# Ordering PE's last-group probability transposes against the residual read of the attention PSUM banks in the pipeline's drain trips

A Trainium2 kernel in raw Bass, reviewed for correctness before it was run.

## The reference

~~~python
import numpy as np
import jax
import jax.numpy as jnp
def _softmax(x, axis=-1):
    return jax.nn.softmax(x, axis=axis)
def _gelu(x):
    return jax.nn.gelu(x, approximate=True)
def _silu(x):
    return jax.nn.silu(x)
def _sigmoid(x):
    return jax.nn.sigmoid(x)
def _layernorm(x, axis=-1, eps=1e-05):
    m = jnp.mean(x, axis=axis, keepdims=True)
    v = jnp.var(x, axis=axis, keepdims=True)
    return (x - m) / jnp.sqrt(v + eps)
def _scatter_add(tgt, idx, src, axis=0):
    return tgt.at[idx].add(src)
def _segment_sum(src, seg, n):
    return jax.ops.segment_sum(src, seg, n)
kernel_name = 'mk_adj_seq_d1_adj_r2_2232e3'
def setup_inputs(seed: int=0):
    np.random.seed(seed)
    _w = jnp.asarray
    def _rec_inputs():
        import jax
        import jax.numpy as jnp
        _gk = jax.random.key(seed)
        x = -0.0005207 + 1.001 * jax.random.normal(jax.random.fold_in(_gk, 1), (64, 128, 256), jnp.float32)
        _a = jax.random.bernoulli(jax.random.fold_in(_gk, 2), 0.0625, (64, 128, 128))
        _a = jnp.logical_or(_a, jnp.swapaxes(_a, -1, -2))
        _a = jnp.logical_or(_a, jnp.eye(128, dtype=bool))
        adj = _a.astype(jnp.int32)
        return (x, adj)
    x, adj = _rec_inputs()
    def _L0_gnn_setup():
        import jax, jax.numpy as jnp
        import numpy as np
        B, S, D, H = (2, 1024, 256, 8)
        HD = D // H
        EPS = 1e-05
        def _ln(x, g, b):
            mu = jnp.mean(x, axis=-1, keepdims=True)
            var = jnp.mean((x - mu) ** 2, axis=-1, keepdims=True)
            return (x - mu) * jax.lax.rsqrt(var + EPS) * g + b
        key = jax.random.key(seed)
        ks = jax.random.split(key, 16)
        x = jax.random.normal(ks[0], (B, S, D), dtype=jnp.float32)
        adj = jax.random.randint(ks[1], (B, S, S), 0, 2, dtype=jnp.int32)
        adj = adj.at[:, jnp.arange(S), jnp.arange(S)].set(1)
        edge_attr = jax.random.normal(ks[2], (B, S, S), dtype=jnp.float32)
        sc = 1.0 / np.sqrt(D)
        p = lambda k, shp: jax.random.normal(k, shp, dtype=jnp.float32) * sc
        return {'x': x, 'adj_matrix': adj, 'edge_attr_matrix': edge_attr, 'ln1_g': jnp.ones((D,)), 'ln1_b': jnp.zeros((D,)), 'ln2_g': jnp.ones((D,)), 'ln2_b': jnp.zeros((D,)), 'wq': p(ks[3], (D, D)), 'bq': jnp.zeros((D,)), 'wk': p(ks[4], (D, D)), 'bk': jnp.zeros((D,)), 'wv': p(ks[5], (D, D)), 'bv': jnp.zeros((D,)), 'wo': p(ks[6], (D, D)), 'bo': jnp.zeros((D,)), 'w1': p(ks[7], (D, 4 * D)), 'b1': jnp.zeros((4 * D,)), 'w2': p(ks[8], (4 * D, D)), 'b2': jnp.zeros((D,))}
    _L0_gnn_all = _L0_gnn_setup()
    _L0_gnn_in = {k: v for k, v in _L0_gnn_all.items() if k in ('ln1_g', 'ln1_b', 'ln2_g', 'ln2_b', 'wq', 'bq', 'wk', 'bk', 'wv', 'bv', 'wo', 'bo', 'w1', 'b1', 'w2', 'b2')}
    del _L0_gnn_all
    return {'x': x, 'adj': adj, 'L0_gnn_ln1_g': _L0_gnn_in['ln1_g'], 'L0_gnn_ln1_b': _L0_gnn_in['ln1_b'], 'L0_gnn_ln2_g': _L0_gnn_in['ln2_g'], 'L0_gnn_ln2_b': _L0_gnn_in['ln2_b'], 'L0_gnn_wq': _L0_gnn_in['wq'], 'L0_gnn_bq': _L0_gnn_in['bq'], 'L0_gnn_wk': _L0_gnn_in['wk'], 'L0_gnn_bk': _L0_gnn_in['bk'], 'L0_gnn_wv': _L0_gnn_in['wv'], 'L0_gnn_bv': _L0_gnn_in['bv'], 'L0_gnn_wo': _L0_gnn_in['wo'], 'L0_gnn_bo': _L0_gnn_in['bo'], 'L0_gnn_w1': _L0_gnn_in['w1'], 'L0_gnn_b1': _L0_gnn_in['b1'], 'L0_gnn_w2': _L0_gnn_in['w2'], 'L0_gnn_b2': _L0_gnn_in['b2']}
def reference(x, adj, L0_gnn_ln1_g, L0_gnn_ln1_b, L0_gnn_ln2_g, L0_gnn_ln2_b, L0_gnn_wq, L0_gnn_bq, L0_gnn_wk, L0_gnn_bk, L0_gnn_wv, L0_gnn_bv, L0_gnn_wo, L0_gnn_bo, L0_gnn_w1, L0_gnn_b1, L0_gnn_w2, L0_gnn_b2):
    import jax
    import jax.numpy as jnp
    def _L0_gnn_ref(x, adj_matrix, edge_attr_matrix, ln1_g, ln1_b, ln2_g, ln2_b, wq, bq, wk, bk, wv, bv, wo, bo, w1, b1, w2, b2):
        import jax, jax.numpy as jnp
        import numpy as np
        B, S, D, H = (2, 1024, 256, 8)
        HD = D // H
        EPS = 1e-05
        def _ln(x, g, b):
            mu = jnp.mean(x, axis=-1, keepdims=True)
            var = jnp.mean((x - mu) ** 2, axis=-1, keepdims=True)
            return (x - mu) * jax.lax.rsqrt(var + EPS) * g + b
        b, s, d = x.shape
        residual = x
        nx = _ln(x, ln1_g, ln1_b)
        q = (nx @ wq + bq).reshape(b, s, H, HD).transpose(0, 2, 1, 3)
        k = (nx @ wk + bk).reshape(b, s, H, HD).transpose(0, 2, 1, 3)
        v = (nx @ wv + bv).reshape(b, s, H, HD).transpose(0, 2, 1, 3)
        adjf = adj_matrix.astype(jnp.float32)
        bias = jnp.where(adj_matrix > 0, 0.1 * edge_attr_matrix * adjf, -jnp.inf)[:, None]
        scores = jnp.einsum('bhqd,bhkd->bhqk', q, k) / np.sqrt(HD) + bias
        attn = jax.nn.softmax(scores, axis=-1)
        out = jnp.einsum('bhqk,bhkd->bhqd', attn, v)
        out = out.transpose(0, 2, 1, 3).reshape(b, s, d)
        x1 = residual + (out @ wo + bo)
        n2 = _ln(x1, ln2_g, ln2_b)
        mlp = jax.nn.gelu(n2 @ w1 + b1, approximate=False) @ w2 + b2
        return x1 + mlp
    x = _L0_gnn_ref(x, adj, adj, L0_gnn_ln1_g, L0_gnn_ln1_b, L0_gnn_ln2_g, L0_gnn_ln2_b, L0_gnn_wq, L0_gnn_bq, L0_gnn_wk, L0_gnn_bk, L0_gnn_wv, L0_gnn_bv, L0_gnn_wo, L0_gnn_bo, L0_gnn_w1, L0_gnn_b1, L0_gnn_w2, L0_gnn_b2)
    return x
_drawn_inputs = setup_inputs
def setup_inputs(seed=0):
    import zlib
    import numpy as np
    out = dict(_drawn_inputs(seed))
    spreads = {'L0_gnn_ln1_g': (1.0, 0.2),
     'L0_gnn_ln1_b': (0.0, 0.1),
     'L0_gnn_ln2_g': (1.0, 0.2),
     'L0_gnn_ln2_b': (0.0, 0.1),
     'L0_gnn_bq': (0.0, 0.267),
     'L0_gnn_bk': (0.0, 0.8),
     'L0_gnn_bv': (0.0, 0.1),
     'L0_gnn_bo': (0.0, 0.1),
     'L0_gnn_b1': (0.0, 0.1),
     'L0_gnn_b2': (0.0, 0.1)}
    factors = {}
    for name, (base, spread) in spreads.items():
        noise = np.random.default_rng([zlib.crc32(name.encode()), seed]).standard_normal(out[name].shape)
        drawn = base * np.exp(spread * noise) if base else spread * noise
        out[name] = jnp.asarray(drawn.astype(out[name].dtype))
    for name, factor in factors.items():
        out[name] = (out[name] * factor).astype(out[name].dtype)
    return out
~~~

## The kernel before

This version failed with a data race:

~~~text
PsumBankConflict: PSUM bank conflict (core 0): PE WRITE(att) and the earlier DVE READ(att) both use PSUM bank 2, partitions 0-31, and nothing orders them: the earlier instruction is DVE instruction #2229 and engine PE is only synchronized with DVE instructions through #2228. Two engines may not access one 2048-byte PSUM bank within the same 32-partition quadrant at the same time, reads included and whether or not their bytes overlap (here partitions 0-127 on DVE and 0-127 on PE): the bank is one single-ported RAM per partition and the hardware does not arbitrate. On trn2 the NEFF runs to completion and NRT reports TRAINIUM_NC_ERROR_TYPE_PSUM_COLLISION (NRT_EXEC_COMPLETED_WITH_ERR, code 1004), a colliding read can return corrupted data and a colliding Activation or DVE write is mostly dropped; measured for every pairing of a PE write, an Activation read or write and a DVE read or write in one block, clean across quadrants and across banks. Order the two with a semaphore wait, or put them on different banks. (neuron-cc's scheduler fences such pairs, in a pass concourse does not run; Tile serializes the accesses to each PSUM bank.)
Prior Instruction I-4139 : DVE TensorTensor out=[dt.float32@x1_set+512:[[1024, 128], [1, 256]]] in=[dt.float32@att_set+1280:[[2048, 128], [1, 256]], dt.float32@x_bo_set+512:[[1024, 128], [1, 256]]] op=AluOpType.add  update:S[d_x1]+=2
[cut]
~~~

~~~python
from contextlib import ExitStack
import concourse.bass as bass
from concourse import mybir
ALU = mybir.AluOpType
ACT = mybir.ActivationFunctionType
F32 = mybir.dt.float32
F32R = mybir.dt.float32r
I32 = mybir.dt.int32
P = 128
D = 256
DC = D // P
NH = 8
HD = D // NH
HC = P // HD
FF = 4 * D
FC = FF // P
GG = 4
T = GG * P
HB = 4
EPS = 1e-5
SCALE = float(HD) ** -0.5
MASKED = 1e30
UNIT = 8
def gnn_layer(nc, x, adj, ln1_g, ln1_b, ln2_g, ln2_b, wq, bq, wk, bk, wv, bv, wo, bo, w1, b1, w2, b2, out):
    NG = x.shape[0] // GG
    xs = x.rearrange("b s d -> (b s) d")
    adjs = adj.rearrange("b s t -> (b s) t")
    outs = out.rearrange("b s d -> (b s) d")
    ROWS = T // UNIT
    with ExitStack() as ctx:
        def sb(name, shape, dt=F32):
            return ctx.enter_context(nc.sbuf_tensor(name, shape, dt))
        def sem(name):
            return ctx.enter_context(nc.semaphore(name))
        raw = {n: sb(f"{n}_raw", [P, s[0], s[1]]) for n, s in
               dict(wq=(DC, D), wk=(DC, D), wv=(DC, D), wo=(DC, D), w1=(DC, FF), w2=(FC, D)).items()}
        hi = {n: sb(f"{n}_hi", list(t.shape), F32R) for n, t in raw.items()}
        lo = {n: sb(f"{n}_lo", list(t.shape), F32R) for n, t in raw.items()}
        ln_cols = sb("ln_cols", [P, 4, DC])
        bias_in = sb("bias_in", [P, 3 * DC + FC])
        bias_col = sb("bias_col", [P, 3 * DC + FC])
        bq_scaled = sb("bq_scaled", [P, DC])
        bo_row = sb("bo_row", [P, D])
        b2_row = sb("b2_row", [P, D])
        ident = sb("ident", [P, P])
        eps_t = sb("eps_t", [P, GG])
        mhalf = sb("mhalf", [P, GG])
        x_in = sb("x_in", [P, GG, D])
        adj_in = sb("adj_in", [P, GG, P], I32)
        adj_m = sb("adj_m", [P, GG, P])
        adj_e = sb("adj_e", [P, GG, P])
        edge_bias = sb("edge_bias", [P, GG, P])
        st1 = sb("st1", [P, GG, 6])
        mv1 = sb("mv1", [P, GG, 2])
        ve1 = sb("ve1", [P, GG])
        rs1 = sb("rs1", [P, GG])
        nx = sb("nx", [P, GG, D])
        nxT_hi = sb("nxT_hi", [P, DC, T], F32R)
        nxT_lo = sb("nxT_lo", [P, DC, T], F32R)
        qT = sb("qT", [P, DC, T])
        kT = sb("kT", [P, DC, T])
        v = sb("v", [P, GG, D])
        x_bo = sb("x_bo", [P, GG, D])
        sneg = sb("sneg", [P, NH, P])
        mneg = sb("mneg", [P, NH])
        prob = sb("prob", [P, 2, NH, P])
        lsum = sb("lsum", [P, NH])
        rinv = sb("rinv", [P, NH])
        r_wide = sb("r_wide", [P, D])
        probT = sb("probT", [P, NH, P])
        rT = sb("rT", [P, DC, P])
        oT = sb("oT", [P, DC, P])
        oT_hi = sb("oT_hi", [P, DC, P], F32R)
        oT_lo = sb("oT_lo", [P, DC, P], F32R)
        x1 = sb("x1", [P, GG, D])
        st2 = sb("st2", [P, GG, 6])
        mv2 = sb("mv2", [P, GG, 2])
        ve2 = sb("ve2", [P, GG])
        rs2 = sb("rs2", [P, GG])
        n2 = sb("n2", [P, GG, D])
        x1_b2 = sb("x1_b2", [P, 2 * GG * D])
        n2T_hi = sb("n2T_hi", [P, DC, T], F32R)
        n2T_lo = sb("n2T_lo", [P, DC, T], F32R)
        h = sb("h", [P, 2, T])
        h_hi = sb("h_hi", [P, HB, T], F32R)
        h_lo = sb("h_lo", [P, HB, T], F32R)
        y = sb("y", [P, GG, D])
        att = ctx.enter_context(nc.psum_tensor("att", [P, 4, 512], F32))
        step = ctx.enter_context(nc.psum_tensor("step", [P, 2, 512], F32))
        mlp = ctx.enter_context(nc.psum_tensor("mlp", [P, 2, 512], F32))
        dma_small, dma_qkv, dma_rest = sem("dma_small"), sem("dma_qkv"), sem("dma_rest")
        d_alone, sp_alone, p_alone = sem("d_alone"), sem("sp_alone"), sem("p_alone")
        dma_x, dma_adj, dma_out = sem("dma_x"), sem("dma_adj"), sem("dma_out")
        p_ident, p_const = sem("p_ident"), sem("p_const")
        a_whi, d_wlo = sem("a_whi"), sem("d_wlo")
        s_bcol, d_bcol, s_bo, d_bo = sem("s_bcol"), sem("d_bcol"), sem("s_bo"), sem("d_bo")
        d_st1, d_mv1, p_ve1, p_rs1, d_nx = sem("d_st1"), sem("d_mv1"), sem("p_ve1"), sem("p_rs1"), sem("d_nx")
        s_nxT, a_nxT, d_nxT = sem("s_nxT"), sem("a_nxT"), sem("d_nxT")
        s_qk, a_qk, s_v, d_v = sem("s_qk"), sem("a_qk"), sem("s_v"), sem("d_v")
        d_adj, d_bias, p_xbo = sem("d_adj"), sem("d_bias"), sem("p_xbo")
        s_score, d_score, a_prob = sem("s_score"), sem("d_score"), sem("a_prob")
        s_probT, a_probT, d_probT = sem("s_probT"), sem("a_probT"), sem("d_probT")
        d_rinv, d_rwide, s_rT, a_rT = sem("d_rinv"), sem("d_rwide"), sem("s_rT"), sem("a_rT")
        s_oT, d_oT, a_oThi, d_oTlo = sem("s_oT"), sem("d_oT"), sem("a_oThi"), sem("d_oTlo")
        s_proj, d_x1, d_st2, d_mv2 = sem("s_proj"), sem("d_x1"), sem("d_st2"), sem("d_mv2")
        p_ve2, p_rs2, d_n2, p_x1b2 = sem("p_ve2"), sem("p_rs2"), sem("d_n2"), sem("p_x1b2")
        s_n2T, a_n2T, d_n2T = sem("s_n2T"), sem("a_n2T"), sem("d_n2T")
        s_up, a_h, d_hhi, d_hlo, s_down, d_y = (sem("s_up"), sem("a_h"), sem("d_hhi"), sem("d_hlo"),
                                                sem("s_down"), sem("d_y"))
        PER = UNIT // GG
        HALF = UNIT // DC
        def wait(eng, semaphore, value):
            if not isinstance(value, int) or value > 0:
                eng.wait_ge(semaphore, value)
        def split_product(psum, w, n_from, n_to, a_hi, a_lo, k, first, last, skip=False):
            for t, (l, r) in enumerate(((lo[w], a_hi), (hi[w], a_lo), (hi[w], a_hi))):
                mm = nc.tensor.matmul(psum, l[:, k, n_from:n_to], r, start=first and t == 0, stop=last and t == 2)
            return mm
        def split_product_rows(psum, a_hi, a_lo, w, k, first, last, skip=False):
            for t, (l, r) in enumerate(((a_hi, lo[w]), (a_lo, hi[w]), (a_hi, hi[w]))):
                mm = nc.tensor.matmul(psum, l, r[:, k, :], start=first and t == 0, stop=last and t == 2,
                                      skip_group_check=skip)
            return mm
        block = ctx.enter_context(nc.Block())
        FIRST, LAST = 3, NG - 2
        def pipeline(eng, body):
            for i in range(FIRST):
                body(UNIT * i, lambda k: 0 <= i + k < NG)
            with eng.Fori(UNIT * FIRST, UNIT * LAST + 1, UNIT) as base:
                body(base, lambda k: True)
            for i in range(LAST + 1, NG + 2):
                body(UNIT * i, lambda k: 0 <= i + k < NG)
        @block.sync
        def _(sp):
            def load_x(g):
                sp.dma_start(x_in[:, :, :], xs[bass.ds(g * ROWS, T), :].rearrange("(j p) d -> p j d", p=P)).then_inc(dma_x, 16)
            def load_adj(g):
                sp.dma_start(adj_in[:, :, :], adjs[bass.ds(g * ROWS, T), :].rearrange("(j p) d -> p j d", p=P)).then_inc(dma_adj, 16)
            load_x(0)
            with nc.allow_non_contiguous_dma(reason="vectors onto partitions, once"):
                for n, vec in enumerate((ln1_g, ln1_b, ln2_g, ln2_b)):
                    sp.dma_start(ln_cols[:, n, :], vec.rearrange("(k p) -> p k", p=P)).then_inc(dma_small, 16)
                for n, vec in enumerate((bq, bk, bv, b1)):
                    k = vec.shape[0] // P
                    sp.dma_start(bias_in[:, DC * n:DC * n + k], vec.rearrange("(k p) -> p k", p=P)).then_inc(dma_small, 16)
            for dst, vec in ((bo_row, bo), (b2_row, b2)):
                sp.dma_start(dst[:, :], vec.rearrange("(a d) -> a d", a=1).to_broadcast([P, D])).then_inc(dma_small, 16)
            for n, w in (("wq", wq), ("wk", wk), ("wv", wv)):
                sp.dma_start(raw[n][:, :, :], w.rearrange("(k p) n -> p k n", p=P)).then_inc(dma_qkv, 16)
            load_adj(0)
            for n, w in (("wo", wo), ("w1", w1), ("w2", w2)):
                sp.dma_start(raw[n][:, :, :], w.rearrange("(k p) n -> p k n", p=P)).then_inc(dma_rest, 16)
            def body(base, has):
                if has(1):
                    sp.wait_ge(d_nx, base + UNIT)
                    sp.wait_ge(p_xbo, base + UNIT)
                    sp.sem_inc(sp_alone, 1)
                    load_x(base + UNIT)
                    sp.wait_ge(d_bias, base + UNIT)
                    sp.sem_inc(sp_alone, 1)
                    load_adj(base + UNIT)
                if has(-2):
                    sp.wait_ge(d_y, base - UNIT)
                    sp.sem_inc(sp_alone, 1)
                    sp.dma_start(outs[bass.ds((base - 2 * UNIT) * ROWS, T), :].rearrange("(j p) d -> p j d", p=P),
                                 y[:, :, :]).then_inc(dma_out, 16)
            pipeline(sp, body)
            sp.wait_ge(dma_out, 16 * NG)
        @block.gpsimd
        def _(pool):
            pool.memset(ident[:, :], 0.0).then_inc(p_const, 1)
            pool.memset(eps_t[:, :], EPS).then_inc(p_const, 1)
            pool.memset(mhalf[:, :], -0.5).then_inc(p_const, 1)
            pool.wait_ge(p_const, 3)
            pool.affine_select(out=ident[:, :], in_=ident[:, :], compare_op=ALU.not_equal, fill=1.0, base=0,
                               pattern=[[-1, P]], channel_multiplier=1).then_inc(p_ident, 1)
            def rstd(mv, ve, rs, js, d_mv, p_ve, p_rs, at, inc):
                j0, j1 = js
                pool.wait_ge(d_mv, at)
                pool.tensor_tensor(ve[:, j0:j1], mv[:, j0:j1, 1], eps_t[:, j0:j1], ALU.add).then_inc(p_ve, inc)
                pool.wait_ge(p_ve, at)
                pool.tensor_tensor(rs[:, j0:j1], ve[:, j0:j1], mhalf[:, j0:j1], ALU.pow).then_inc(p_rs, inc)
            def add_bo(ga, j):
                wait(pool, d_x1, ga - UNIT + PER * (j + 1))
                pool.wait_ge(dma_x, 2 * ga + 16)
                pool.tensor_tensor(x_bo[:, j, :], x_in[:, j, :], bo_row[:, :], ALU.add).then_inc(p_xbo, PER)
            def add_b2(g, j):
                pool.wait_ge(d_x1, g + PER * (j + 1))
                wait(pool, d_y, g - UNIT)
                pool.sem_inc(p_alone, 1)
                pool.tensor_tensor(x1_b2[:, bass.ds(((g // UNIT) % 2) * (GG * D) + j * D, D)], x1[:, j, :],
                                   b2_row[:, :], ALU.add).then_inc(p_x1b2, PER)
            def rstd2(g, j):
                rstd(mv2, ve2, rs2, (j, j + 1), d_mv2, p_ve2, p_rs2, g + PER * (j + 1), PER)
            rstd(mv1, ve1, rs1, (0, GG), d_mv1, p_ve1, p_rs1, UNIT, UNIT)
            pool.wait_ge(d_bo, 1)
            for j in range(GG):
                add_bo(0, j)
            def body(base, has):
                if has(-1):
                    rstd2(base - UNIT, 3)
                    if has(0):
                        add_bo(base, 3)
                    add_b2(base - UNIT, 3)
                if has(0):
                    rstd2(base, 0)
                if has(1):
                    rstd(mv1, ve1, rs1, (0, GG), d_mv1, p_ve1, p_rs1, base + 2 * UNIT, UNIT)
                    add_bo(base + UNIT, 0)
                if has(0):
                    rstd2(base, 1)
                    add_b2(base, 0)
                    add_b2(base, 1)
                if has(1):
                    add_bo(base + UNIT, 1)
                if has(0):
                    rstd2(base, 2)
                    add_b2(base, 2)
                if has(1):
                    add_bo(base + UNIT, 2)
            pipeline(pool, body)
        @block.tensor
        def _(pe):
            pe.wait_ge(dma_small, 160)
            pe.wait_ge(dma_qkv, 48)
            pe.wait_ge(dma_rest, 48)
            col = 0
            for n, ln_b, chunks in (("wq", 1, DC), ("wk", 1, DC), ("wv", 1, DC), ("w1", 3, FC)):
                for m in range(chunks):
                    for k in range(DC):
                        mm = nc.tensor.matmul(att[:, 0, col:col + 1], raw[n][:, k, m * P:(m + 1) * P],
                                              ln_cols[:, ln_b, k:k + 1], start=(k == 0), stop=(k == DC - 1))
                    col += 1
            mm.then_inc(s_bcol, 1)
            pe.wait_ge(d_bcol, 1)
            for k in range(DC):
                mm = nc.tensor.matmul(att[:, 1, 0:D], bias_col[:, 2 * DC + k:2 * DC + k + 1].to_broadcast([P, P]),
                                      raw["wo"][:, k, :], start=(k == 0), stop=(k == DC - 1))
            mm.then_inc(s_bo, 1)
            pe.wait_ge(p_ident, 1)
            def nx_transpose(ga, k, freed=None):
                if freed is not None:
                    pe.wait_ge(a_h, freed)
                if k == 0:
                    pe.wait_ge(d_nx, ga + UNIT)
                for j in range(GG):
                    mm = nc.tensor.transpose(step[:, k, j * P:(j + 1) * P], nx[:, j, k * P:(k + 1) * P], ident[:, :])
                mm.then_inc(s_nxT, HALF)
            def project_qk(ga, m):
                if m == 0:
                    pe.wait_ge(d_nxT, ga + UNIT)
                if m >= 2:
                    pe.wait_ge(a_qk, ga + PER * (m - 1))
                w, c0 = ("wq", "wk")[m % 2], (m // 2) * P
                for k in range(DC):
                    mm = split_product(step[:, m % 2, :], w, c0, c0 + P, nxT_hi[:, k, :], nxT_lo[:, k, :], k,
                                       k == 0, k == DC - 1)
                mm.then_inc(s_qk, PER)
            def project_v(g, j):
                if j == 3:
                    pe.wait_ge(a_rT, g + PER * 2)
                to = att[:, 2 if j == 3 else 3, D:2 * D]
                for k in range(DC):
                    mm = split_product_rows(to, nxT_hi[:, k, j * P:(j + 1) * P],
                                            nxT_lo[:, k, j * P:(j + 1) * P], "wv", k, k == 0, k == DC - 1)
                mm.then_inc(s_v, PER)
            def scores(g, j):
                wait(pe, d_x1, g + PER * (j - 1))
                for hh in range(NH):
                    if j == 0 and hh % HC == 0:
                        pe.wait_ge(a_qk, g + 2 * PER * (hh // HC + 1))
                    r0 = (hh % HC) * HD
                    mm = nc.tensor.matmul(att[:, hh % 4, (hh // 4) * P:(hh // 4 + 1) * P],
                                          qT[r0:r0 + HD, hh // HC, j * P:(j + 1) * P],
                                          kT[r0:r0 + HD, hh // HC, j * P:(j + 1) * P], start=True, stop=True,
                                          tile_position=(r0, 0))
                mm.then_inc(s_score, PER)
            def prob_transpose(g, j, others):
                if others is not None:
                    pe.wait_ge(d_score, others)
                for half in range(2):
                    pe.wait_ge(a_prob, g + PER * j + half + 1)
                    for i in range(4):
                        mm = nc.tensor.transpose(att[:, half, i * P:(i + 1) * P], prob[:, j % 2, 4 * half + i, :],
                                                 ident[:, :])
                    mm.then_inc(s_probT, 1)
                pe.wait_ge(d_rwide, g + PER * (j + 1))
                for c in range(DC):
                    mm = nc.tensor.transpose(att[:, 2, c * P:(c + 1) * P], r_wide[:, c * P:(c + 1) * P], ident[:, :])
                mm.then_inc(s_rT, PER)
            def weigh_values(g, j, last_v):
                pe.wait_ge(d_v, last_v)
                pe.wait_ge(a_probT, g + PER * (j + 1))
                pe.wait_ge(d_probT, g + PER * (j + 1))
                for hh in range(NH):
                    p0 = (hh % HC) * HD
                    mm = nc.tensor.matmul(att[p0:p0 + HD, 3, (hh // HC) * P:(hh // HC + 1) * P],
                                          v[:, j, hh * HD:(hh + 1) * HD], probT[:, hh, :], start=True, stop=True,
                                          tile_position=(0, p0))
                mm.then_inc(s_oT, PER)
            def project_out(g, j):
                pe.wait_ge(a_rT, g + PER * (j + 1))
                pe.wait_ge(d_oTlo, g + PER * (j + 1))
                for k in range(DC):
                    mm = split_product_rows(att[:, 2, D:2 * D], oT_hi[:, k, :], oT_lo[:, k, :], "wo", k,
                                            k == 0, k == DC - 1)
                mm.then_inc(s_proj, PER)
            def n2_transpose(gc, k, freed):
                if freed is not None:
                    pe.wait_ge(a_h, freed)
                if k == 0:
                    pe.wait_ge(d_n2, gc + UNIT)
                for j in range(GG):
                    mm = nc.tensor.transpose(step[:, k, j * P:(j + 1) * P], n2[:, j, k * P:(k + 1) * P], ident[:, :])
                mm.then_inc(s_n2T, HALF)
            def mlp_up(gc, c, projected=None):
                if c == 0:
                    pe.wait_ge(d_n2T, gc + UNIT)
                if c in (2, 3, 4, 7):
                    pe.wait_ge(a_h, gc + c - 1)
                if projected is not None:
                    pe.wait_ge(a_qk, projected)
                for k in range(DC):
                    mm = split_product(step[:, c % 2, :], "w1", c * P, (c + 1) * P, n2T_hi[:, k, :], n2T_lo[:, k, :], k,
                                       k == 0, k == DC - 1)
                mm.then_inc(s_up, 1)
            def mlp_down(gc, c):
                if c == 0:
                    wait(pe, d_y, gc)
                pe.wait_ge(d_hlo, gc + c + 1)
                for j in range(GG):
                    mm = split_product_rows(mlp[:, j // 2, (j % 2) * D:(j % 2 + 1) * D],
                                            h_hi[:, c % HB, j * P:(j + 1) * P], h_lo[:, c % HB, j * P:(j + 1) * P],
                                            "w2", c, c == 0 and j % 2 == 0, c == FC - 1, skip=True)
                mm.then_inc(s_down, 1)
            pe.wait_ge(d_wlo, 3)
            for k in range(DC):
                nx_transpose(0, k)
            for m in range(2 * DC):
                project_qk(0, m)
            pe.wait_ge(d_wlo, 6)
            pe.wait_ge(d_bo, 1)
            def body(base, has):
                before, ahead, two_ago = base - UNIT, base + UNIT, base - 2 * UNIT
                def after_scores(j):
                    return base + PER * (j + 1) if has(0) else None
                if has(0):
                    scores(base, 0)
                if has(-2):
                    mlp_up(two_ago, 5, base + UNIT if has(0) else None)
                    mlp_up(two_ago, 6)
                if has(-1):
                    prob_transpose(before, 3, after_scores(0))
                if has(-2):
                    mlp_down(two_ago, 3)
                if has(0):
                    if not has(-1):
                        pe.wait_ge(d_score, base + PER)
                    project_v(base, 0)
                if has(-1):
                    weigh_values(before, 3, base + PER if has(0) else base)
                if has(-2):
                    mlp_down(two_ago, 4)
                if has(-1):
                    project_out(before, 3)
                if has(-2):
                    mlp_up(two_ago, 7)
                if has(0):
                    if not has(-1):
                        pe.wait_ge(d_v, base + PER)
                    scores(base, 1)
                if has(-2):
                    mlp_down(two_ago, 5)
                if has(-1):
                    for k in range(DC):
                        n2_transpose(before, k, base - 2 * UNIT + 7 + k if has(-2) else None)
                if has(0):
                    prob_transpose(base, 0, after_scores(1))
                if has(-2):
                    mlp_down(two_ago, 6)
                if has(0):
                    project_v(base, 1)
                    weigh_values(base, 0, base + 2 * PER)
                if has(-2):
                    mlp_down(two_ago, 7)
                if has(-1):
                    mlp_up(before, 0)
                if has(0):
                    project_out(base, 0)
                if has(-1):
                    mlp_up(before, 1)
                if has(0):
                    scores(base, 2)
                if has(-1):
                    mlp_up(before, 2)
                    mlp_up(before, 3)
                if has(0):
                    prob_transpose(base, 1, after_scores(2))
                if has(-1):
                    mlp_down(before, 0)
                if has(0):
                    project_v(base, 3)
                    project_v(base, 2)
                    weigh_values(base, 1, base + UNIT)
                if has(-1):
                    mlp_down(before, 1)
                if has(0):
                    project_out(base, 1)
                if has(-1):
                    mlp_up(before, 4)
                if has(0):
                    scores(base, 3)
                if has(1):
                    nx_transpose(ahead, 0, before + 5 if has(-1) else None)
                    nx_transpose(ahead, 1)
                if has(-1):
                    mlp_down(before, 2)
                if has(0):
                    prob_transpose(base, 2, after_scores(3))
                if has(1):
                    project_qk(ahead, 0)
                if has(0):
                    weigh_values(base, 2, base + UNIT)
                if has(1):
                    project_qk(ahead, 1)
                if has(0):
                    project_out(base, 2)
                if has(1):
                    project_qk(ahead, 2)
                    project_qk(ahead, 3)
            pipeline(pe, body)
        @block.scalar
        def _(act):
            act.wait_ge(dma_small, 160)
            act.wait_ge(dma_qkv, 48)
            for n in ("wq", "wk", "wv"):
                for k in range(DC):
                    w = act.activation(hi[n][:, k, :], raw[n][:, k, :], ACT.Identity, scale=ln_cols[:, 0, k:k + 1])
                w.then_inc(a_whi, 1)
            act.wait_ge(dma_rest, 48)
            act.copy(hi["wo"][:, :, :], raw["wo"][:, :, :]).then_inc(a_whi, 1)
            for k in range(DC):
                w = act.activation(hi["w1"][:, k, :], raw["w1"][:, k, :], ACT.Identity, scale=ln_cols[:, 2, k:k + 1])
            w.then_inc(a_whi, 1)
            act.copy(hi["w2"][:, :, :], raw["w2"][:, :, :]).then_inc(a_whi, 1)
            def nxT_high(ga, k):
                act.wait_ge(s_nxT, ga + HALF * (k + 1))
                act.copy(nxT_hi[:, k, :], step[:, k, :]).then_inc(a_nxT, HALF)
            def qk_out(ga, m):
                act.wait_ge(s_qk, ga + PER * (m + 1))
                c = m // 2
                if m % 2 == 0:
                    i = act.activation(qT[:, c, :], step[:, 0, :], ACT.Identity, bias=bq_scaled[:, c:c + 1], scale=SCALE)
                else:
                    i = act.activation(kT[:, c, :], step[:, 1, :], ACT.Identity, bias=bias_col[:, DC + c:DC + c + 1])
                i.then_inc(a_qk, PER)
            def n2T_high(gc, k):
                act.wait_ge(s_n2T, gc + HALF * (k + 1))
                act.copy(n2T_hi[:, k, :], step[:, k, :]).then_inc(a_n2T, HALF)
            def gelu(gc, c):
                act.wait_ge(s_up, gc + c + 1)
                if c >= 2:
                    act.wait_ge(d_hlo, gc + c - 1)
                act.activation(h[:, c % 2, :], step[:, c % 2, :], ACT.Gelu,
                               bias=bias_col[:, 3 * DC + c:3 * DC + c + 1]).then_inc(a_h, 1)
            def softmax(g, j):
                for half in range(2):
                    act.wait_ge(d_score, g + PER * j + half + 1)
                    for hh in range(4 * half, 4 * half + 4):
                        i = act.activation(prob[:, j % 2, hh, :], sneg[:, hh, :], ACT.Exp, bias=mneg[:, hh:hh + 1],
                                           scale=-1.0, accum_out=lsum[:, hh:hh + 1])
                    i.then_inc(a_prob, 1)
            def probT_out(g, j):
                act.wait_ge(s_probT, g + PER * j + 1)
                act.copy(probT[:, 0:4, :], att[:, 0, :].rearrange("p (h q) -> p h q", h=4)).then_inc(a_probT, PER)
            def rT_out(g, j):
                act.wait_ge(s_rT, g + PER * (j + 1))
                act.copy(rT[:, :, :], att[:, 2, 0:D].rearrange("p (c q) -> p c q", c=DC)).then_inc(a_rT, PER)
            def oT_high(g, j):
                act.wait_ge(d_oT, g + PER * (j + 1))
                act.copy(oT_hi[:, :, :], oT[:, :, :]).then_inc(a_oThi, PER)
            act.wait_ge(d_bcol, 2)
            for k in range(DC):
                nxT_high(0, k)
            for m in range(2 * DC):
                qk_out(0, m)
            def body(base, has):
                before, ahead, two_ago = base - UNIT, base + UNIT, base - 2 * UNIT
                if has(0):
                    softmax(base, 0)
                if has(-1):
                    probT_out(before, 3)
                    rT_out(before, 3)
                if has(-2):
                    gelu(two_ago, 5)
                if has(-1):
                    oT_high(before, 3)
                if has(-2):
                    gelu(two_ago, 6)
                    gelu(two_ago, 7)
                if has(0):
                    softmax(base, 1)
                    probT_out(base, 0)
                if has(-1):
                    n2T_high(before, 0)
                    n2T_high(before, 1)
                if has(0):
                    rT_out(base, 0)
                    oT_high(base, 0)
                if has(-1):
                    gelu(before, 0)
                    gelu(before, 1)
                if has(0):
                    softmax(base, 2)
                    probT_out(base, 1)
                    rT_out(base, 1)
                if has(-1):
                    gelu(before, 2)
                if has(0):
                    oT_high(base, 1)
                if has(-1):
                    gelu(before, 3)
                    gelu(before, 4)
                if has(1):
                    nxT_high(ahead, 0)
                    nxT_high(ahead, 1)
                if has(0):
                    softmax(base, 3)
                    probT_out(base, 2)
                    rT_out(base, 2)
                if has(1):
                    qk_out(ahead, 0)
                if has(0):
                    oT_high(base, 2)
                if has(1):
                    qk_out(ahead, 1)
                    qk_out(ahead, 2)
                    qk_out(ahead, 3)
            pipeline(act, body)
        @block.vector
        def _(dve):
            def low(out_, full, high):
                return dve.tensor_tensor(out_, full, high.bitcast(F32), ALU.subtract)
            def ln_stats(src, st, mv, js, d_st, d_mv, at, inc):
                for j in js:
                    i = dve.bn_stats(st[:, j, :], src[:, j, :])
                i.then_inc(d_st, inc)
                dve.wait_ge(d_st, at)
                dve.sem_inc(d_alone, 1)
                for j in js:
                    i = dve.bn_aggr(mv[:, j, :], st[:, j, :])
                i.then_inc(d_mv, inc)
            def ln1_stats(ga):
                dve.wait_ge(dma_x, 2 * ga + 16)
                ln_stats(x_in, st1, mv1, range(GG), d_st1, d_mv1, ga + UNIT, UNIT)
            def ln1_apply(ga):
                dve.wait_ge(p_rs1, ga + UNIT)
                for j in range(GG):
                    i = dve.tensor_scalar(nx[:, j, :], x_in[:, j, :], mv1[:, j, 0:1], rs1[:, j:j + 1],
                                          ALU.subtract, ALU.mult)
                i.then_inc(d_nx, UNIT)
            def nxT_low(ga, k):
                dve.wait_ge(a_nxT, ga + HALF * (k + 1))
                low(nxT_lo[:, k, :], step[:, k, :], nxT_hi[:, k, :]).then_inc(d_nxT, HALF)
            def v_out(g, j):
                dve.wait_ge(s_v, g + PER * ((0, 1, 3, 2)[j] + 1))
                dve.tensor_copy(v[:, j, :], att[:, 2 if j == 3 else 3, D:2 * D]).then_inc(d_v, PER)
            def edges(ga):
                dve.wait_ge(dma_adj, 2 * ga + 16)
                dve.tensor_scalar(adj_m[:, :, :], adj_in[:, :, :], 0.0, 1.0, ALU.is_gt, ALU.subtract).then_inc(d_adj, HALF)
                dve.scalar_tensor_tensor(out=adj_e[:, :, :], in0=adj_in[:, :, :], scalar=0.1, in1=adj_in[:, :, :],
                                         op0=ALU.mult, op1=ALU.mult).then_inc(d_adj, HALF)
                dve.wait_ge(d_adj, ga + UNIT)
                dve.scalar_tensor_tensor(out=edge_bias[:, :, :], in0=adj_m[:, :, :], scalar=MASKED, in1=adj_e[:, :, :],
                                         op0=ALU.mult, op1=ALU.add).then_inc(d_bias, UNIT)
            def score_max(g, j):
                if j == 0:
                    dve.wait_ge(d_bias, g + UNIT)
                dve.wait_ge(s_score, g + PER * (j + 1))
                dve.sem_inc(d_alone, 1)
                for hh in range(NH):
                    i = dve.tensor_tensor_reduce(out=sneg[:, hh, :], in0=att[:, hh % 4, (hh // 4) * P:(hh // 4 + 1) * P],
                                                 in1=edge_bias[:, j, :], scale=-1.0, scalar=3e38, op0=ALU.add,
                                                 op1=ALU.min, accum_out=mneg[:, hh:hh + 1])
                    if hh % 4 == 3:
                        i.then_inc(d_score, 1)
            def sums_inverse(g, j):
                dve.wait_ge(a_prob, g + PER * (j + 1))
                dve.reciprocal(rinv[:, :], lsum[:, :]).then_inc(d_rinv, PER)
                dve.wait_ge(d_rinv, g + PER * (j + 1))
                dve.tensor_copy(r_wide[:, :].rearrange("p (h d) -> p h d", h=NH),
                                rinv[:, :].unsqueeze(2).to_broadcast([P, NH, HD])).then_inc(d_rwide, PER)
            def probT_out(g, j):
                dve.wait_ge(s_probT, g + PER * (j + 1))
                dve.tensor_copy(probT[:, 4:8, :], att[:, 1, :].rearrange("p (h q) -> p h q", h=4)).then_inc(d_probT, PER)
            def normalise(g, j):
                dve.wait_ge(s_oT, g + PER * (j + 1))
                dve.wait_ge(a_rT, g + PER * (j + 1))
                dve.tensor_tensor(oT[:, :, :], att[:, 3, 0:D].rearrange("p (c q) -> p c q", c=DC), rT[:, :, :],
                                  ALU.mult).then_inc(d_oT, PER)
                dve.wait_ge(a_oThi, g + PER * (j + 1))
                low(oT_lo[:, :, :], oT[:, :, :], oT_hi[:, :, :]).then_inc(d_oTlo, PER)
            def residual(g, j):
                dve.wait_ge(p_xbo, g + PER * (j + 1))
                wait(dve, p_x1b2, g - UNIT + PER * (j + 1))
                dve.wait_ge(s_proj, g + PER * (j + 1))
                dve.tensor_tensor(x1[:, j, :], att[:, 2, D:2 * D], x_bo[:, j, :], ALU.add).then_inc(d_x1, PER)
                dve.wait_ge(d_x1, g + PER * (j + 1))
                ln_stats(x1, st2, mv2, (j,), d_st2, d_mv2, g + PER * (j + 1), PER)
            def ln2_apply(g, j):
                dve.wait_ge(p_rs2, g + PER * (j + 1))
                dve.tensor_scalar(n2[:, j, :], x1[:, j, :], mv2[:, j, 0:1], rs2[:, j:j + 1], ALU.subtract,
                                  ALU.mult).then_inc(d_n2, PER)
            def n2T_low(gc, k):
                dve.wait_ge(a_n2T, gc + HALF * (k + 1))
                low(n2T_lo[:, k, :], step[:, k, :], n2T_hi[:, k, :]).then_inc(d_n2T, HALF)
            def h_split(gc, c):
                dve.wait_ge(a_h, gc + c + 1)
                if c >= HB:
                    dve.wait_ge(s_down, gc + c - HB + 1)
                dve.tensor_copy(h_hi[:, c % HB, :], h[:, c % 2, :]).then_inc(d_hhi, 1)
                dve.wait_ge(d_hhi, gc + c + 1)
                low(h_lo[:, c % HB, :], h[:, c % 2, :], h_hi[:, c % HB, :]).then_inc(d_hlo, 1)
            def y_out(gc):
                dve.wait_ge(s_down, gc + UNIT)
                dve.wait_ge(p_x1b2, gc + UNIT)
                wait(dve, dma_out, 2 * gc)
                for half in range(2):
                    resid = x1_b2[:, bass.ds(((gc // UNIT) % 2) * (GG * D) + half * 2 * D, 2 * D)]
                    dve.tensor_tensor(y[:, 2 * half:2 * half + 2, :], mlp[:, half, :].rearrange("p (j d) -> p j d", j=2),
                                      resid.rearrange("p (j d) -> p j d", j=2), ALU.add).then_inc(d_y, HALF)
            ln1_stats(0)
            dve.wait_ge(dma_small, 160)
            for m, n in enumerate(("wq", "wk", "wv")):
                dve.wait_ge(a_whi, m + 1)
                for k in range(DC):
                    i = dve.scalar_tensor_tensor(out=lo[n][:, k, :], in0=raw[n][:, k, :], scalar=ln_cols[:, 0, k:k + 1],
                                                 in1=hi[n][:, k, :].bitcast(F32), op0=ALU.mult, op1=ALU.subtract)
                i.then_inc(d_wlo, 1)
            ln1_apply(0)
            dve.wait_ge(s_bcol, 1)
            dve.tensor_tensor(bias_col[:, :], att[:, 0, 0:3 * DC + FC], bias_in[:, :], ALU.add).then_inc(d_bcol, 1)
            dve.wait_ge(d_bcol, 1)
            dve.tensor_scalar(bq_scaled[:, :], bias_col[:, 0:DC], SCALE, None, ALU.mult).then_inc(d_bcol, 1)
            dve.wait_ge(s_bo, 1)
            dve.tensor_tensor(bo_row[:, :], att[:, 1, 0:D], bo_row[:, :], ALU.add).then_inc(d_bo, 1)
            for k in range(DC):
                nxT_low(0, k)
            edges(0)
            dve.wait_ge(a_whi, 4)
            low(lo["wo"][:, :, :], raw["wo"][:, :, :], hi["wo"][:, :, :]).then_inc(d_wlo, 1)
            dve.wait_ge(a_whi, 6)
            for k in range(DC):
                i = dve.scalar_tensor_tensor(out=lo["w1"][:, k, :], in0=raw["w1"][:, k, :], scalar=ln_cols[:, 2, k:k + 1],
                                             in1=hi["w1"][:, k, :].bitcast(F32), op0=ALU.mult, op1=ALU.subtract)
            i.then_inc(d_wlo, 1)
            low(lo["w2"][:, :, :], raw["w2"][:, :, :], hi["w2"][:, :, :]).then_inc(d_wlo, 1)
            def body(base, has):
                before, ahead, two_ago = base - UNIT, base + UNIT, base - 2 * UNIT
                if has(0):
                    score_max(base, 0)
                if has(-1):
                    probT_out(before, 3)
                if has(0):
                    v_out(base, 0)
                if has(-1):
                    normalise(before, 3)
                if has(-2):
                    h_split(two_ago, 5)
                if has(-1):
                    residual(before, 3)
                if has(-2):
                    h_split(two_ago, 6)
                if has(0):
                    sums_inverse(base, 0)
                if has(-1):
                    ln2_apply(before, 3)
                if has(-2):
                    h_split(two_ago, 7)
                if has(0):
                    score_max(base, 1)
                    probT_out(base, 0)
                if has(-1):
                    n2T_low(before, 0)
                    n2T_low(before, 1)
                if has(0):
                    v_out(base, 1)
                    normalise(base, 0)
                    sums_inverse(base, 1)
                    residual(base, 0)
                if has(1):
                    ln1_stats(ahead)
                if has(-1):
                    h_split(before, 0)
                if has(0):
                    ln2_apply(base, 0)
                if has(0):
                    score_max(base, 2)
                if has(-2):
                    y_out(two_ago)
                if has(0):
                    probT_out(base, 1)
                if has(-1):
                    h_split(before, 1)
                if has(0):
                    v_out(base, 3)
                    v_out(base, 2)
                    normalise(base, 1)
                if has(-1):
                    h_split(before, 2)
                if has(0):
                    residual(base, 1)
                    sums_inverse(base, 2)
                    ln2_apply(base, 1)
                if has(1):
                    ln1_apply(ahead)
                if has(0):
                    score_max(base, 3)
                if has(1):
                    nxT_low(ahead, 0)
                    nxT_low(ahead, 1)
                if has(0):
                    probT_out(base, 2)
                if has(-1):
                    h_split(before, 3)
                if has(0):
                    normalise(base, 2)
                    sums_inverse(base, 3)
                    residual(base, 2)
                if has(-1):
                    h_split(before, 4)
                if has(0):
                    ln2_apply(base, 2)
                if has(1):
                    edges(ahead)
            pipeline(dve, body)
_INS = ['x', 'adj'] + ['L0_gnn_' + n for n in ('ln1_g', 'ln1_b', 'ln2_g', 'ln2_b', 'wq', 'bq', 'wk', 'bk', 'wv', 'bv',
                                              'wo', 'bo', 'w1', 'b1', 'w2', 'b2')]
_OUTS = [((64, 128, 256), 'float32')]
def kernel(**inputs):
    import numpy as _np
    import concourse.bacc as _bacc
    from concourse import mybir as _mybir
    from concourse.bass_utils import run_bass_kernel_spmd as _run
    nc = _bacc.Bacc("TRN2", target_bir_lowering=False, num_devices=1)
    arrays, args = {}, []
    for name in _INS:
        a = _np.ascontiguousarray(inputs[name])
        arrays[f"in_{name}_dram"] = a
        args.append(nc.dram_tensor(f"in_{name}_dram", a.shape, _mybir.dt.from_np(a.dtype), kind="ExternalInput").ap())
    for i, (shape, dtype) in enumerate(_OUTS):
        dt = _mybir.dt.from_np(_np.dtype(dtype))
        args.append(nc.dram_tensor(f"out_{i}_dram", shape, dt, kind="ExternalOutput").ap())
    gnn_layer(nc, *args)
    r = _run(nc, [arrays], core_ids=[0])
    got = tuple(r.results[0][f"out_{i}_dram"] for i in range(len(_OUTS)))
    return got[0]
~~~

## The change

The kernel runs a graph-attention layer as a software pipeline over 16 groups, with hand-placed semaphores between five engines. In the drain trip that has no new group, `prob_transpose(before, 3, None)` has no score wait to lean on, so PE could write `att` bank 2 while DVE still read it for the residual of step 2. The change makes that branch wait on `d_x1` up to step `j`. This is the same bound that `scores` of a following group would have supplied.

~~~diff
--- before.py
+++ after.py
@@ -277,8 +277,10 @@
                 mm.then_inc(s_score, PER)
             def prob_transpose(g, j, others):
                 if others is not None:
                     pe.wait_ge(d_score, others)
+                else:
+                    pe.wait_ge(d_x1, g + PER * j)
                 for half in range(2):
                     pe.wait_ge(a_prob, g + PER * j + half + 1)
                     for i in range(4):
                         mm = nc.tensor.transpose(att[:, half, i * P:(i + 1) * P], prob[:, j % 2, 4 * half + i, :],
~~~

## The check

The check is the build for the chip, then a run in the instruction-level simulator with its race detector on. The run must end, and the outputs must be finite and agree with the reference within bounds. The ways it can end:

A. it passes
B. a data race: two accesses to the same memory (SBUF, PSUM or DRAM) that nothing orders, a PSUM bank conflict among them
C. a semaphore race: a wait that different increments can meet, or an increment or clear that is not ordered with a wait and can change what the wait sees
D. deadlock or hang: instructions wait on each other for ever, whether the build finds the cycle, the simulator stops, or the run times out
E. NaN or inf turns up in an output or on the way
F. wrong values: finite, but they differ from the reference by more than the check allows
G. a read of memory that was never written or still holds another tile's data, or an access out of bounds
H. the build refuses the kernel: no space, an operand or instruction that the hardware rules do not allow, or a check of the builder such as low-precision accumulation
I. the chip stops the program with an error

## The review, before the run

**Scope.** NG = 16, UNIT = 8, PER = 2, HALF = 4. `pipeline` emits trips 0–2, loops trips 3–14, then emits 15, 16 and 17. `others` is None only in trip 16, where `has(0)` is false, so the new wait is issued once, with g = 120 and j = 3.

**The reported conflict.** The value is `g + PER * j` = 126, which residuals 0, 1 and 2 of group 15 reach. In full trips `scores(base, 0)` waits for `base - PER`, the same bound. The wait stands before all bank writes of `prob_transpose`, so `residual(15, 2)` is ordered before the bank 2 transposes. Closed.

**Can the new wait hang?** `residual(15, 2)` needs `s_proj` 126 from `project_out(15, 2)`, which PE issues in trip 15. It needs `p_xbo` 126 and `p_x1b2` 118, both from pool trip 14. All precede the wait. Safe.

**Other `att` banks in trip 16.**
- Banks 0 and 1: `weigh_values(15, 2)` already waited for `a_probT` and `d_probT` at 126. Safe.
- Bank 2, `rT_out`: `project_out` waits for `a_rT`. Safe.
- Bank 3: `d_probT` 128 comes after `normalise(15, 2)` in DVE order. Safe.
- The last scores: `prob_transpose(15, 2, ...)` waited for `d_score` 128. Safe.

**`mlp` banks.** `mlp_down(15, 0)` waits for `d_y` 120, which is `y_out(14)`. Safe.

**`h`, `h_hi`, `h_lo`.** `gelu(15, 0)` waits for `s_up` 121. That increment follows `mlp_down(14, 7)` on PE, so the old halves are consumed. `h_split(15, 4)` waits for `s_down` 121. Safe.

**Stores.** `y_out(14)` waits for `dma_out` 224 = 16·14, which matches the 14 stores issued before. Safe.

**`step` banks, the least trusted place.** `mlp_up` guards reuse with `if c in (2, 3, 4, 7): pe.wait_ge(a_h, gc + c - 1)`. Chunks 5 and 6 have no `a_h` wait. They rely on `projected`, the `a_qk` wait, which exists only if `has(0)`.

In trip 16, `mlp_up(14, 5, None)` is still covered. In trip 15 PE waited in `weigh_values(15, 2)` for `a_probT` 126. ACT issues that `probT_out` after `gelu(before, 3)` and `gelu(before, 4)`.

In trip 17 only `has(-2)` holds, with `two_ago` = 120. `mlp_up(15, 3)` filled `step[:, 1, :]`, and `gelu(15, 3)` reads it and raises `a_h` to 124. PE's waits from there on are:
- `mlp_down(15, 0)`: `d_y` 120 and `d_hlo` 121.
- `mlp_down(15, 1)`: `d_hlo` 122.
- `mlp_up(15, 4)`: `a_h` 123, which is `gelu(15, 2)`.
- `mlp_down(15, 2)`: `d_hlo` 123, which is `h_split(15, 2)`. That in turn waited only for `a_h` 123.

No attention work stands between, because `has(0)` is false in trip 16. The next PE instruction is `mlp_up(15, 5)`, which writes `step[:, 1, :]` with no wait. PE is ordered with ACT only through `gelu(15, 2)`, so nothing orders the write behind `gelu(15, 3)`'s read of the same bank and bytes. `mlp_up(15, 6)` has the same gap on bank 0 against `gelu(15, 4)`.

DVE is probably the slower side here, so `gelu(15, 3)` likely finishes in time. The earlier tool message, however, judges by synchronization through numbered instructions, not by timing. The PSUM page of the Trainium skill likewise requires accesses by two engines to one bank and quadrant to be ordered. The earlier version stopped in trip 16, so this place was never reached.

**Numerics.** The high/low `float32r` split, the `-MASKED` bias and negated max, and the folding of LayerNorm gain and bias into the weights agree with the reference. No unwritten read was found.

Chances: A 5%, B 90%, C 1%, D 1%, E 0.5%, F 1.5%, G 0.5%, H 0.3%, I 0.2%.

Forecast: B

## The result

The version failed with a data race.

~~~text
PsumBankConflict: PSUM bank conflict (core 0): PE WRITE(step) and the earlier Activation READ(step) both use PSUM bank 5, partitions 0-31, and nothing orders them: the earlier instruction is Activation instruction #966 and engine PE is only synchronized with Activation instructions through #965. Two engines may not access one 2048-byte PSUM bank within the same 32-partition quadrant at the same time, reads included and whether or not their bytes overlap (here partitions 0-127 on Activation and 0-127 on PE): the bank is one single-ported RAM per partition and the hardware does not arbitrate. On trn2 the NEFF runs to completion and NRT reports TRAINIUM_NC_ERROR_TYPE_PSUM_COLLISION (NRT_EXEC_COMPLETED_WITH_ERR, code 1004), a colliding read can return corrupted data and a colliding Activation or DVE write is mostly dropped; measured for every pairing of a PE write, an Activation read or write and a DVE read or write in one block, clean across quadrants and across banks. Order the two with a semaphore wait, or put them on different banks. (neuron-cc's scheduler fences such pairs, in a pass concourse does not run; Tile serializes the accesses to each PSUM bank.)
Prior Instruction I-3102 : ACT Activation wait:S[d_hlo]>=122 out=[dt.float32@h_set+512:[[1024, 128], [1, 512]]] in=[dt.float32@step_set+512:[[1024, 128], [1, 512]], dt.float32@bias_col_set+9:[[14, 128], [1, 1]], 1, 0] func=ActivationFunctionType.Gelu  update:S[a_h]++1
Current Instruction I-2452 :  PE Matmult out=[dt.float32@step_set+512:[[1024, 128], [1, 512]]] in=[dt.float32r@n2T_hi_set:[[1024, 128], [1, 512]], dt.float32r@w1_lo_set+640:[[2048, 128], [1, 128]]] start_tensor_calc=True stop_tensor_calc=False tile_size=(128, 128) tile_position=(0, 0) 
~~~

## The repair

A later version passed the same check. Against the failing version:

~~~diff
--- before.py
+++ after.py
@@ -318,10 +318,10 @@
             def mlp_up(gc, c, projected=None):
                 if c == 0:
                     pe.wait_ge(d_n2T, gc + UNIT)
-                if c in (2, 3, 4, 7):
-                    pe.wait_ge(a_h, gc + c - 1)
                 if projected is not None:
                     pe.wait_ge(a_qk, projected)
+                elif c >= 2:
+                    pe.wait_ge(a_h, gc + c - 1)
                 for k in range(DC):
                     mm = split_product(step[:, c % 2, :], "w1", c * P, (c + 1) * P, n2T_hi[:, k, :], n2T_lo[:, k, :], k,
                                        k == 0, k == DC - 1)
@@ -350,7 +350,7 @@
                     scores(base, 0)
                 if has(-2):
                     mlp_up(two_ago, 5, base + UNIT if has(0) else None)
-                    mlp_up(two_ago, 6)
+                    mlp_up(two_ago, 6, base + UNIT if has(0) else None)
                 if has(-1):
                     prob_transpose(before, 3, after_scores(0))
                 if has(-2):
~~~

## Which parts matter

Each of these was run through the same check:

- only the part of the repair at lines 321 to 325 (from `if c in (2, 3, 4, 7):`) of the failing version: passed the check
- only the part of the repair at lines 353 to 353 (from `mlp_up(two_ago, 6)`) of the failing version: failed with a data race, as before

## Why

**What the message names.** The ACT instruction reads `bias_col_set+9`. `gelu` takes column `3 * DC + c` = 6 + c, so c = 3. Its wait `S[d_hlo]>=122` is `gc + c - 1`, so gc = 120, which is group 15. The PE instruction reads `w1_lo_set+640`, which is 5·128, so it is the first matmul of an `mlp_up` with c = 5. Both touch `step_set+512`, which is `step[:, 1, :]`. With `att` on banks 0–3 and `step` on banks 4–5, that is bank 5.

**Which trip.** `gelu(120, 3)` is issued where `before` = 120, so base = 128, trip 16. `mlp_up(120, 5, ...)` is issued where `two_ago` = 120, so base = 136, trip 17.

**The fault.** `mlp_up` guards reuse of its `step` bank with `if c in (2, 3, 4, 7):` and `pe.wait_ge(a_h, gc + c - 1)`. Chunks 5 and 6 are left out. Chunk 5 is covered by `pe.wait_ge(a_qk, projected)`, and chunk 6 follows it in PE order.

In a full trip that is enough. In the trip before it, ACT issued `qk_out(ahead, ...)` after `gelu(before, 3)` and `gelu(before, 4)`. That trip's `ahead` is this trip's `base`, so `a_qk` at `base + UNIT` implies both reads are over. The argument is `base + UNIT if has(0) else None`, so in trips 16 and 17 the wait disappears.

Trip 16 is still covered. `weigh_values(120, 2)` in trip 15 waited for `a_probT` 126, and ACT issues that copy after `gelu(112, 4)`.

Trip 17 has no such cover, because trip 16 runs no attention work for a current group. PE's last waits in trip 16 are these:
- `mlp_up(120, 4)` waits for `a_h` 123, which is `gelu(120, 2)`.
- `mlp_down(120, 2)` waits for `d_hlo` 123. `h_split(120, 2)` had itself waited on ACT only up to `a_h` 123.

In trip 16 ACT issues `gelu(120, 3)` directly after `gelu(120, 2)`. This fits "Activation instruction #966" with PE "only synchronized with Activation instructions through #965". The next PE matmuls belong to `mlp_up(120, 5, None)` and overwrite bank 5 with no wait. The missing bound is `a_h` 124. `mlp_up(120, 6)` has the same gap on `step[:, 0, :]` against `gelu(120, 4)`, with missing bound 125. The message does not name it.

The new `pe.wait_ge(d_x1, g + PER * j)` does not cause this. It ordered the earlier `att` access, so the run got further and met an ordering that was already missing.

**The repair.** The part at lines 321 to 325 passed alone, so it is the cure. With `projected` absent, every c >= 2 now waits for `gc + c - 1`: 124 for chunk 5 and 125 for chunk 6 in trip 17. Chunks 2, 3, 4 and 7 keep the bounds they had. This is a real ordering: each wait is met only when the `gelu` that read the bank has completed. It does not merely silence the detector.

The part at line 353 failed alone "with a data race, as before". It passes `base + UNIT if has(0) else None` to chunk 6, which is None in trip 17 and a wait that chunk 5 has already made in full trips. It has no part in curing the race. With the first part in place, it only makes chunk 6 use the already met `a_qk` wait instead of an `a_h` wait in trips that have a current group.

**Not settled.** Adding only chunk 5 to the old list was not run; by the code it would leave chunk 6 open. Whether the two accesses really overlapped in time is not shown, since the message speaks only of missing order.

## On a chip

It could do harm: the Trainium skill's PSUM page says a TensorE write meeting a ScalarE read in one bank and quadrant raises `PSUM_COLLISION` (status 1004) and mostly gives the reader wrong data. By the code, PE also overwrites the very columns that `gelu(120, 3)` reads, so an early write could spoil the last group's values. Nothing shown says whether the two would meet in time on a chip.

## The review in hindsight

The forecast was right, and it named the two instructions of the tool's message. The deciding step was to list PE's waits in the drain trips one by one and compare them with `a_h`: "The next PE instruction is `mlp_up(15, 5)`, which writes `step[:, 1, :]` with no wait."

Two habits led there. The review asked which guard the unlisted chunks 5 and 6 depend on, and found that the `a_qk` wait "exists only if `has(0)`". It then tested trip 16 and trip 17 separately. It closed trip 16 through `a_probT` 126 and found no counterpart in trip 17.

It also refused to rest on timing. It noted that `gelu(15, 3)` "likely finishes in time" and that the checker judges by synchronization. It saw the matching gap for chunk 6 as well, and the cure that passed closes that gap too. No real flaw appears in the part that decided.

## What to carry to other kernels

In a software pipeline with hand-placed semaphores, check each drain trip by itself: a buffer may be protected only by a wait that belongs to another stage and vanishes when that stage has no work. For every chunk left out of a reuse guard, name the wait that replaces it and confirm that it is still issued in the last trips. After one race is repaired, go through the remaining trips again, since the message may have named only the first one. Order accesses to a PSUM bank with a semaphore, not with an expectation about which engine is slower.
